# A change to a kernel

A Trainium2 kernel in Tile. Each change is traced through the code before it is run; then its result is given, and at the end why.

## The inputs

From the reference program:

~~~python
kernel_name = 'mk_decoder_preln_d1_seqx_r4_683c66'
~~~

The reference program's inputs, by name, type and shape:

~~~text
x: float32 [32, 128, 256]
ctx_1024: float32 [32, 128, 256]
L0_attn_Wq: float32 [256, 256]
L0_attn_bq: float32 [256]
L0_attn_Wk: float32 [256, 256]
L0_attn_bk: float32 [256]
L0_attn_Wv: float32 [256, 256]
L0_attn_bv: float32 [256]
L0_attn_Wo: float32 [256, 256]
L0_attn_bo: float32 [256]
L0_xattn_Wq: float32 [256, 256]
L0_xattn_Wk: float32 [256, 256]
L0_xattn_Wv: float32 [256, 256]
L0_ffn_w1_w: float32 [1024, 256]
L0_ffn_w1_s: float32 [1024]
L0_ffn_w2_w: float32 [1024, 256]
L0_ffn_w2_s: float32 [1024]
L0_ffn_h1_w: float32 [1024, 1024]
L0_ffn_h1_s: float32 [1024]
L0_ffn_h2_w: float32 [1024, 1024]
L0_ffn_h2_s: float32 [1024]
L0_ffn_w3_w: float32 [256, 1024]
L0_ffn_w3_s: float32 [256]
~~~

## The kernel

This version passes the check below.

~~~python
from contextlib import ExitStack
import concourse.bass as bass
import concourse.tile as tile
from concourse import mybir
from concourse.bass import ts
from concourse.masks import make_identity, make_upper_triangular
from concourse._compat import with_exitstack
F32 = mybir.dt.float32
AF = mybir.ActivationFunctionType
ALU = mybir.AluOpType
AX = mybir.AxisListType
PSUM = bass.MemoryType.PSUM
P = 128
B, S, D = 32, 128, 256
H, HD = 16, 16
HID = 1024
DC = D // P
HC = HID // P
NB = 4
TB = NB * S
NBLK = B // NB
G = 4
VW = HD + 1
LN_EPS = 1e-5
ATTN_EPS = 1e-6
QK_SCALE = 0.25
@with_exitstack
def decoder_block_kernel(
    ctx: ExitStack,
    tc: tile.TileContext,
    x: bass.AP,
    ctxT: bass.AP,
    wattn: bass.AP,
    w1T: bass.AP,
    w2T: bass.AP,
    h1T: bass.AP,
    h2T: bass.AP,
    w3T: bass.AP,
    cols: bass.AP,
    rows: bass.AP,
    out: bass.AP,
):
    nc = tc.nc
    const = ctx.enter_context(tc.tile_pool(name="const", bufs=1))
    xpool = ctx.enter_context(tc.tile_pool(name="xpool", bufs=1))
    small = ctx.enter_context(tc.tile_pool(name="small", bufs=4))
    ln = ctx.enter_context(tc.tile_pool(name="ln", bufs=2))
    ident = const.tile([P, P], F32, name="ident")
    make_identity(nc, ident)
    causal = const.tile([P, P], F32, name="causal")
    make_upper_triangular(nc, causal, val=1.0, diag=True)
    eps = const.tile([P, 1], F32, name="eps")
    nc.gpsimd.memset(eps, LN_EPS)
    col = const.tile([P, cols.shape[1]], F32, name="col")
    nc.scalar.dma_start(out=col, in_=cols)
    C_PAR, C_PARS, C_BQ, C_BK, C_W1, C_W2, C_H1, C_H2 = 0, 2, 4, 6, 8, 16, 24, 32
    row = const.tile([P, 3, D], F32, name="row")
    nc.scalar.dma_start(out=row, in_=rows.partition_broadcast(P))
    xs = [xpool.tile([P, NB, D], F32, tag=f"x{n}", name=f"x{n}") for n in range(NBLK)]
    w1 = const.tile([P, DC, HID], F32, name="w1")
    w2 = const.tile([P, DC, HID], F32, name="w2")
    h1 = const.tile([P, HC, HID], F32, name="h1")
    def batch(b):
        return xs[b // NB][:, b % NB, :]
    def stats(mv, b):
        st = small.tile([P, 6], F32, tag="st", name="st")
        nc.vector.bn_stats(out=st, in_=batch(b))
        nc.vector.bn_aggr(out=mv[:, b, :], in_=st)
    def inverse_deviation(mv, rstd, b0, b1):
        nc.scalar.activation(rstd[:, b0:b1], mv[:, b0:b1, 1], AF.Sqrt, bias=eps)
        nc.vector.reciprocal(rstd[:, b0:b1], rstd[:, b0:b1])
    def normed_transposed(ps, mv, rstd, blk):
        xnT = ln.tile([P, DC, TB], F32, tag="xnT", name="xnT")
        xns = []
        for j in range(NB):
            b = blk * NB + j
            xn = ln.tile([P, D], F32, tag="xn", name="xn", bufs=6)
            nc.vector.tensor_scalar(
                xn, batch(b), mv[:, b, 0:1], rstd[:, b : b + 1], ALU.subtract, ALU.mult
            )
            xns.append(xn)
        for c in range(DC):
            pt = ps.tile([P, TB], F32, tag="mm", name="pt")
            for j in range(NB):
                nc.tensor.transpose(pt[:, ts(j, S)], xns[j][:, ts(c, P)], ident)
            nc.scalar.copy(xnT[:, c, :], pt)
        return xnT
    def project(ps, w, src, c):
        pp = ps.tile([P, TB], F32, tag="mm", name="pp")
        for d in range(DC):
            nc.tensor.matmul(
                pp, lhsT=w[:, d, ts(c, P)], rhs=src[:, d, :], start=(d == 0), stop=(d == DC - 1)
            )
        return pp
    def token_major(ps, w, src, j):
        pp = ps.tile([P, TB], F32, tag="mm", name="pv")
        for d in range(DC):
            nc.tensor.matmul(
                pp[:, :D], lhsT=src[:, d, ts(j, S)], rhs=w[:, d, :], start=(d == 0), stop=(d == DC - 1)
            )
        return pp[:, :D]
    def slot(h):
        c, g, e = h // 8, (h % 8) // 2, h % 2
        return g, 2 * c + e
    mv1 = const.tile([P, B, 2], F32, name="mv1")
    rstd1 = const.tile([P, B], F32, name="rstd1")
    mv2 = const.tile([P, B, 2], F32, name="mv2")
    rstd2 = const.tile([P, B], F32, name="rstd2")
    mv3 = const.tile([P, B, 2], F32, name="mv3")
    rstd3 = const.tile([P, B], F32, name="rstd3")
    with tc.tile_pool(name="wa", bufs=1) as wa, tc.tile_pool(
        name="qk", bufs=2
    ) as qkp, tc.tile_pool(name="att", bufs=2) as att, tc.tile_pool(
        name="ps_mm", bufs=4, space=PSUM
    ) as ps_mm, tc.tile_pool(name="ps_sc", bufs=1, space=PSUM) as ps_sc:
        W = wa.tile([P, 7, DC, D], F32, name="W")
        nc.sync.dma_start(out=xs[0], in_=x[0:NB].rearrange("b s d -> s b d"))
        for n in range(7):
            nc.sync.dma_start(out=W[:, n], in_=wattn[n].rearrange("(c p) o -> p c o", p=P))
            if n + 1 < NBLK:
                nc.sync.dma_start(
                    out=xs[n + 1], in_=x[(n + 1) * NB : (n + 2) * NB].rearrange("b s d -> s b d")
                )
        WQ, WK, WV, WO, XQ, XK, XV = (W[:, n] for n in range(7))
        def values_tile():
            v = att.tile([P, H, VW], F32, tag="v", name="v", bufs=3)
            nc.gpsimd.memset(v[:, :, HD:VW], 1.0)
            return v
        def weighted_values(weights, v):
            po = ps_mm.tile([P, TB], F32, tag="mm", name="po")
            for h in range(H):
                g, k = slot(h)
                nc.tensor.matmul(
                    po[:, h * VW : (h + 1) * VW],
                    lhsT=weights[g][:, k, :],
                    rhs=v[:, h, :],
                    start=True,
                    stop=True,
                )
            return po[:, : H * VW].rearrange("p (h w) -> p h w", w=VW)
        def divided(po, add):
            rden = small.tile([P, H], F32, tag="rden", name="rden")
            if add:
                nc.vector.tensor_scalar(rden, po[:, :, HD], add, None, ALU.add)
                nc.vector.reciprocal(rden, rden)
            else:
                nc.vector.reciprocal(rden, po[:, :, HD])
            o = att.tile([P, D], F32, tag="o", name="o", bufs=3)
            nc.vector.tensor_tensor(
                o.rearrange("p (h e) -> p h e", e=HD),
                po[:, :, 0:HD],
                rden.unsqueeze(2).to_broadcast([P, H, HD]),
                ALU.mult,
            )
            return o
        for b in range(NB):
            stats(mv1, b)
        inverse_deviation(mv1, rstd1, 0, NB)
        for b in range(NB, B):
            stats(mv1, b)
        inverse_deviation(mv1, rstd1, NB, B)
        def elu_plus_one(pp, bias):
            e = att.tile([P, TB], F32, tag="e", name="e")
            nc.scalar.activation(e, pp, AF.Exp, bias=bias)
            r = att.tile([P, TB], F32, tag="r", name="r")
            nc.scalar.activation(r, pp, AF.Relu, bias=bias)
            return e, r
        def finish_linear(b, weights, v):
            o = divided(weighted_values(weights, v), ATTN_EPS)
            pt = ps_mm.tile([P, TB], F32, tag="mm", name="pot")
            for c in range(DC):
                nc.tensor.transpose(pt[:, ts(c, P)], o[:, ts(c, P)], ident)
            oT = att.tile([P, DC, S], F32, tag="oT", name="oT")
            nc.scalar.copy(oT.rearrange("p c s -> p (c s)"), pt[:, : DC * S])
            nc.gpsimd.tensor_tensor(batch(b), batch(b), row[:, 1, :], ALU.add)
            nc.vector.tensor_tensor(batch(b), token_major(ps_mm, WO, oT, 0), batch(b), ALU.add)
            stats(mv2, b)
        pending = None
        for blk in range(NBLK):
            xnT = normed_transposed(ps_mm, mv1, rstd1, blk)
            kT = qkp.tile([P, DC, TB], F32, tag="a", name="kT")
            q2 = qkp.tile([P, DC, 2, TB], F32, tag="a2", name="q2")
            for c in range(DC):
                e, r = elu_plus_one(project(ps_mm, WK, xnT, c), col[:, C_BK + c : C_BK + c + 1])
                nc.vector.scalar_tensor_tensor(kT[:, c, :], e, 1.0, r, ALU.min, ALU.add)
                e, r = elu_plus_one(project(ps_mm, WQ, xnT, c), col[:, C_BQ + c : C_BQ + c + 1])
                nc.vector.scalar_tensor_tensor(r, e, 1.0, r, ALU.min, ALU.add)
                for par in range(2):
                    nc.vector.tensor_scalar(
                        q2[:, c, par, :], r, col[:, C_PAR + par : C_PAR + par + 1], None, ALU.mult
                    )
            for j in range(NB):
                b = blk * NB + j
                v = values_tile()
                nc.vector.tensor_tensor(
                    v[:, :, 0:HD],
                    token_major(ps_mm, WV, xnT, j).rearrange("p (h e) -> p h e", e=HD),
                    row[:, 0, :].rearrange("p (h e) -> p h e", e=HD),
                    ALU.add,
                )
                weights = []
                for g in range(G):
                    sc = ps_sc.tile([P, 4, S], F32, tag=f"sc{g}", name=f"sc{g}")
                    for c in range(DC):
                        nc.tensor.matmul(
                            sc[:, 2 * c : 2 * c + 2, :],
                            lhsT=kT[32 * g : 32 * g + 32, c, ts(j, S)],
                            rhs=q2[32 * g : 32 * g + 32, c, :, ts(j, S)],
                            start=True,
                            stop=True,
                        )
                    at = att.tile([P, 4, S], F32, tag="at", name="at", bufs=8)
                    nc.vector.tensor_tensor(
                        at, sc, causal.unsqueeze(1).to_broadcast([P, 4, S]), ALU.mult
                    )
                    weights.append(at)
                if pending is not None:
                    finish_linear(*pending)
                pending = (b, weights, v)
        finish_linear(*pending)
        inverse_deviation(mv2, rstd2, 0, B)
        nc.sync.dma_start(out=w1, in_=w1T.rearrange("(c p) o -> p c o", p=P))
        nc.sync.dma_start(out=w2, in_=w2T.rearrange("(c p) o -> p c o", p=P))
        nc.sync.dma_start(out=h1, in_=h1T.rearrange("(c p) o -> p c o", p=P))
        def finish_softmax(b, weights, v):
            o = divided(weighted_values(weights, v), None)
            nc.gpsimd.tensor_tensor(batch(b), batch(b), o, ALU.add)
            stats(mv3, b)
        pending = None
        for blk in range(NBLK):
            cT = att.tile([P, DC, TB], F32, tag="cT", name="cT")
            nc.sync.dma_start(out=cT, in_=ctxT[:, ts(blk, TB)].rearrange("(c p) t -> p c t", p=P))
            k2 = qkp.tile([P, DC, 2, TB], F32, tag="a2", name="k2")
            for c in range(DC):
                pk = project(ps_mm, XK, cT, c)
                for par in range(2):
                    nc.scalar.activation(
                        k2[:, c, par, :], pk, AF.Copy, scale=col[:, C_PARS + par : C_PARS + par + 1]
                    )
            xnT = normed_transposed(ps_mm, mv2, rstd2, blk)
            qT = qkp.tile([P, DC, TB], F32, tag="a", name="qT")
            for c in range(DC):
                nc.scalar.copy(qT[:, c, :], project(ps_mm, XQ, xnT, c))
            for j in range(NB):
                b = blk * NB + j
                v = values_tile()
                nc.vector.tensor_copy(
                    v[:, :, 0:HD], token_major(ps_mm, XV, cT, j).rearrange("p (h e) -> p h e", e=HD)
                )
                weights = []
                for g in range(G):
                    sc = ps_sc.tile([P, 4, S], F32, tag=f"sc{g}", name=f"sx{g}")
                    for c in range(DC):
                        nc.tensor.matmul(
                            sc[:, 2 * c : 2 * c + 2, :],
                            lhsT=qT[32 * g : 32 * g + 32, c, ts(j, S)],
                            rhs=k2[32 * g : 32 * g + 32, c, :, ts(j, S)],
                            start=True,
                            stop=True,
                        )
                    mx = small.tile([P, 4], F32, tag="mx", name="mx")
                    nc.vector.tensor_reduce(mx, sc, AX.X, ALU.max)
                    pr = att.tile([P, 4, S], F32, tag="pr", name="pr", bufs=4)
                    nc.vector.tensor_tensor(
                        pr, sc, mx.unsqueeze(2).to_broadcast([P, 4, S]), ALU.subtract
                    )
                    nc.scalar.activation(pr, pr, AF.Exp)
                    pt = ps_mm.tile([P, 4, S], F32, tag="mm", name="ppt")
                    for k in range(4):
                        nc.tensor.transpose(pt[:, k, :], pr[:, k, :], ident)
                    at = att.tile([P, 4, S], F32, tag="at", name="prT", bufs=8)
                    nc.scalar.copy(at, pt)
                    weights.append(at)
                if pending is not None:
                    finish_softmax(*pending)
                pending = (b, weights, v)
        finish_softmax(*pending)
        inverse_deviation(mv3, rstd3, 0, B)
    with tc.tile_pool(name="wf", bufs=1) as wf, tc.tile_pool(
        name="hid", bufs=2
    ) as hid, tc.tile_pool(name="ps_f", bufs=8, space=PSUM) as ps_f:
        h2 = wf.tile([P, HC, HID], F32, name="h2")
        nc.sync.dma_start(out=h2, in_=h2T.rearrange("(c p) o -> p c o", p=P))
        w3 = wf.tile([P, HC, D], F32, name="w3")
        nc.sync.dma_start(out=w3, in_=w3T.rearrange("(c p) o -> p c o", p=P))
        def hidden(w, src, c):
            pp = ps_f.tile([P, TB], F32, tag="mm", name="ph")
            for k in range(HC):
                nc.tensor.matmul(
                    pp, lhsT=w[:, k, ts(c, P)], rhs=src[k], start=(k == 0), stop=(k == HC - 1)
                )
            return pp
        def gelu_layer(w, src, c_scale):
            res = []
            for c in range(HC):
                t = hid.tile([P, TB], F32, tag="h", name="hg", bufs=26)
                nc.scalar.activation(
                    t, hidden(w, src, c), AF.Gelu, scale=col[:, c_scale + c : c_scale + c + 1]
                )
                res.append(t)
            return res
        for blk in range(NBLK):
            xnT = normed_transposed(ps_f, mv3, rstd3, blk)
            h = []
            for c in range(HC):
                sil = hid.tile([P, TB], F32, tag="sil", name="sil", bufs=3)
                nc.scalar.activation(
                    sil, project(ps_f, w1, xnT, c), AF.Silu, scale=col[:, C_W1 + c : C_W1 + c + 1]
                )
                t = hid.tile([P, TB], F32, tag="h", name="hs", bufs=26)
                nc.vector.scalar_tensor_tensor(
                    t, project(ps_f, w2, xnT, c), col[:, C_W2 + c : C_W2 + c + 1], sil, ALU.mult, ALU.mult
                )
                h.append(t)
            h = gelu_layer(h1, h, C_H1)
            h = gelu_layer(h2, h, C_H2)
            for j in range(NB):
                b = blk * NB + j
                py = ps_f.tile([P, TB], F32, tag="mm", name="py")
                for k in range(HC):
                    nc.tensor.matmul(
                        py[:, :D],
                        lhsT=h[k][:, ts(j, S)],
                        rhs=w3[:, k, :],
                        start=(k == 0),
                        stop=(k == HC - 1),
                    )
                y = hid.tile([P, D], F32, tag="y", name="y", bufs=3)
                nc.vector.tensor_tensor(y, py[:, :D], row[:, 2, :], ALU.mult)
                nc.gpsimd.tensor_tensor(y, y, batch(b), ALU.add)
                nc.sync.dma_start(out=out[b], in_=y)
def kernel(**inputs):
    import numpy as np
    import concourse.bacc as bacc
    from concourse.bass_utils import run_bass_kernel_spmd as run
    a = {k: np.asarray(v) for k, v in inputs.items()}
    def columns(v):
        return v.reshape(-1, P).T
    odd = (np.arange(P) // HD) % 2
    parity = np.stack([1 - odd, odd], axis=1).astype(np.float32)
    scaled_parity = np.where(parity > 0, np.float32(QK_SCALE), np.float32(0))
    arrays = {
        "x": a["x"],
        "ctxT": a["ctx_1024"].reshape(B * S, D).T,
        "wattn": np.stack(
            [
                a[n].T
                for n in (
                    "L0_attn_Wq", "L0_attn_Wk", "L0_attn_Wv", "L0_attn_Wo",
                    "L0_xattn_Wq", "L0_xattn_Wk", "L0_xattn_Wv",
                )
            ]
        ),
        "w1T": a["L0_ffn_w1_w"].T,
        "w2T": a["L0_ffn_w2_w"].T,
        "h1T": a["L0_ffn_h1_w"].T,
        "h2T": a["L0_ffn_h2_w"].T,
        "w3T": a["L0_ffn_w3_w"].T,
        "cols": np.concatenate(
            [parity, scaled_parity]
            + [
                columns(a[n])
                for n in (
                    "L0_attn_bq", "L0_attn_bk",
                    "L0_ffn_w1_s", "L0_ffn_w2_s", "L0_ffn_h1_s", "L0_ffn_h2_s",
                )
            ],
            axis=1,
        ),
        "rows": np.stack([a["L0_attn_bv"], a["L0_attn_bo"], a["L0_ffn_w3_s"]]),
    }
    nc = bacc.Bacc("TRN2", target_bir_lowering=False, num_devices=1)
    ins, args = {}, []
    for name, v in arrays.items():
        v = np.ascontiguousarray(v)
        ins[f"in_{name}_dram"] = v
        args.append(
            nc.dram_tensor(f"in_{name}_dram", v.shape, mybir.dt.from_np(v.dtype), kind="ExternalInput").ap()
        )
    args.append(nc.dram_tensor("out_0_dram", (B, S, D), F32, kind="ExternalOutput").ap())
    with tile.TileContext(nc) as tc:
        decoder_block_kernel(tc, *args)
    r = run(nc, [ins], core_ids=[0])
    return r.results[0]["out_0_dram"]
~~~

## The check

Each version is built for the chip and then run in the instruction-level simulator with its race detector on. The run must end, and the outputs must be finite and agree with the reference within bounds. A version can fail by a data race, a semaphore race, a deadlock, NaN or inf, wrong values, a read of memory that it has not written, or a refusal by the build. The simulator fills memory that was never written with NaN and refuses most reads of bytes that still belong to an earlier tile. Tile gives a tile its slot at its first write; tiles of one tag take their slots in the order in which the code first writes them, while other ready work may be reordered; a deadlock over slots is found when the kernel is built.

## Change 1, to the kernel above

~~~diff
--- before.py
+++ after.py
@@ -6,6 +6,7 @@
 from concourse.masks import make_identity, make_upper_triangular
 from concourse._compat import with_exitstack
 F32 = mybir.dt.float32
+F32R = mybir.dt.float32r
 AF = mybir.ActivationFunctionType
 ALU = mybir.AluOpType
 AX = mybir.AxisListType
@@ -23,6 +24,11 @@
 VW = HD + 1
 LN_EPS = 1e-5
 ATTN_EPS = 1e-6
+FFN_SLICES = (
+    [(m, k, HID) for m in (0, 1) for k in range(DC)]
+    + [(m, k, HID) for m in (2, 3) for k in range(HC)]
+    + [(4, k, D) for k in range(HC)]
+)
 QK_SCALE = 0.25
 @with_exitstack
 def decoder_block_kernel(
@@ -44,7 +50,6 @@
     const = ctx.enter_context(tc.tile_pool(name="const", bufs=1))
     xpool = ctx.enter_context(tc.tile_pool(name="xpool", bufs=1))
     small = ctx.enter_context(tc.tile_pool(name="small", bufs=4))
-    ln = ctx.enter_context(tc.tile_pool(name="ln", bufs=2))
     ident = const.tile([P, P], F32, name="ident")
     make_identity(nc, ident)
     causal = const.tile([P, P], F32, name="causal")
@@ -57,9 +62,6 @@
     row = const.tile([P, 3, D], F32, name="row")
     nc.scalar.dma_start(out=row, in_=rows.partition_broadcast(P))
     xs = [xpool.tile([P, NB, D], F32, tag=f"x{n}", name=f"x{n}") for n in range(NBLK)]
-    w1 = const.tile([P, DC, HID], F32, name="w1")
-    w2 = const.tile([P, DC, HID], F32, name="w2")
-    h1 = const.tile([P, HC, HID], F32, name="h1")
     def batch(b):
         return xs[b // NB][:, b % NB, :]
     def stats(mv, b):
@@ -69,21 +71,26 @@
     def inverse_deviation(mv, rstd, b0, b1):
         nc.scalar.activation(rstd[:, b0:b1], mv[:, b0:b1, 1], AF.Sqrt, bias=eps)
         nc.vector.reciprocal(rstd[:, b0:b1], rstd[:, b0:b1])
-    def normed_transposed(ps, mv, rstd, blk):
-        xnT = ln.tile([P, DC, TB], F32, tag="xnT", name="xnT")
+    def normed(ln, mv, rstd, blk):
         xns = []
         for j in range(NB):
             b = blk * NB + j
-            xn = ln.tile([P, D], F32, tag="xn", name="xn", bufs=6)
+            xn = ln.tile([P, D], F32, tag="xn", name="xn", bufs=4)
             nc.vector.tensor_scalar(
                 xn, batch(b), mv[:, b, 0:1], rstd[:, b : b + 1], ALU.subtract, ALU.mult
             )
             xns.append(xn)
+        return xns
+    def transposed(ps, xns, c):
+        pt = ps.tile([P, TB], F32, tag="mm", name="pt")
+        for j in range(NB):
+            nc.tensor.transpose(pt[:, ts(j, S)], xns[j][:, ts(c, P)], ident)
+        return pt
+    def normed_transposed(ps, ln, mv, rstd, blk):
+        xnT = ln.tile([P, DC, TB], F32, tag="xnT", name="xnT")
+        xns = normed(ln, mv, rstd, blk)
         for c in range(DC):
-            pt = ps.tile([P, TB], F32, tag="mm", name="pt")
-            for j in range(NB):
-                nc.tensor.transpose(pt[:, ts(j, S)], xns[j][:, ts(c, P)], ident)
-            nc.scalar.copy(xnT[:, c, :], pt)
+            nc.scalar.copy(xnT[:, c, :], transposed(ps, xns, c))
         return xnT
     def project(ps, w, src, c):
         pp = ps.tile([P, TB], F32, tag="mm", name="pp")
@@ -108,7 +115,26 @@
     rstd2 = const.tile([P, B], F32, name="rstd2")
     mv3 = const.tile([P, B, 2], F32, name="mv3")
     rstd3 = const.tile([P, B], F32, name="rstd3")
-    with tc.tile_pool(name="wa", bufs=1) as wa, tc.tile_pool(
+    W1, W2, H1 = (
+        const.tile([P, w.shape[0] // P, w.shape[1]], F32R, name=n)
+        for n, w in (("W1", w1T), ("W2", w2T), ("H1", h1T))
+    )
+    flags = const.tile([P, len(FFN_SLICES)], F32, name="flags")
+    def load_exact(stages, n, dst):
+        which, k, width = FFN_SLICES[n]
+        stage = stages.tile([P, HID], F32, tag="stage", name="stage")
+        nc.sync.dma_start(
+            out=stage[:, :width], in_=(w1T, w2T, h1T, h2T, w3T)[which][ts(k, P), :]
+        )
+        high = dst[:, k, :]
+        nc.gpsimd.tensor_copy(high, stage[:, :width])
+        nc.vector.scalar_tensor_tensor(
+            stage[:, :width], stage[:, :width], 1.0, high.bitcast(F32), ALU.mult, ALU.not_equal,
+            accum_out=flags[:, n : n + 1],
+        )
+    with tc.tile_pool(name="wa", bufs=1) as wa, tc.tile_pool(name="ln", bufs=2) as ln, tc.tile_pool(
+        name="stages", bufs=2
+    ) as stages, tc.tile_pool(
         name="qk", bufs=2
     ) as qkp, tc.tile_pool(name="att", bufs=2) as att, tc.tile_pool(
         name="ps_mm", bufs=4, space=PSUM
@@ -177,7 +203,7 @@
             stats(mv2, b)
         pending = None
         for blk in range(NBLK):
-            xnT = normed_transposed(ps_mm, mv1, rstd1, blk)
+            xnT = normed_transposed(ps_mm, ln, mv1, rstd1, blk)
             kT = qkp.tile([P, DC, TB], F32, tag="a", name="kT")
             q2 = qkp.tile([P, DC, 2, TB], F32, tag="a2", name="q2")
             for c in range(DC):
@@ -219,9 +245,9 @@
                 pending = (b, weights, v)
         finish_linear(*pending)
         inverse_deviation(mv2, rstd2, 0, B)
-        nc.sync.dma_start(out=w1, in_=w1T.rearrange("(c p) o -> p c o", p=P))
-        nc.sync.dma_start(out=w2, in_=w2T.rearrange("(c p) o -> p c o", p=P))
-        nc.sync.dma_start(out=h1, in_=h1T.rearrange("(c p) o -> p c o", p=P))
+        for n, (which, _, _) in enumerate(FFN_SLICES):
+            if which <= 2:
+                load_exact(stages, n, (W1, W2, H1)[which])
         def finish_softmax(b, weights, v):
             o = divided(weighted_values(weights, v), None)
             nc.gpsimd.tensor_tensor(batch(b), batch(b), o, ALU.add)
@@ -237,7 +263,7 @@
                     nc.scalar.activation(
                         k2[:, c, par, :], pk, AF.Copy, scale=col[:, C_PARS + par : C_PARS + par + 1]
                     )
-            xnT = normed_transposed(ps_mm, mv2, rstd2, blk)
+            xnT = normed_transposed(ps_mm, ln, mv2, rstd2, blk)
             qT = qkp.tile([P, DC, TB], F32, tag="a", name="qT")
             for c in range(DC):
                 nc.scalar.copy(qT[:, c, :], project(ps_mm, XQ, xnT, c))
@@ -276,56 +302,141 @@
                 pending = (b, weights, v)
         finish_softmax(*pending)
         inverse_deviation(mv3, rstd3, 0, B)
-    with tc.tile_pool(name="wf", bufs=1) as wf, tc.tile_pool(
-        name="hid", bufs=2
-    ) as hid, tc.tile_pool(name="ps_f", bufs=8, space=PSUM) as ps_f:
-        h2 = wf.tile([P, HC, HID], F32, name="h2")
-        nc.sync.dma_start(out=h2, in_=h2T.rearrange("(c p) o -> p c o", p=P))
-        w3 = wf.tile([P, HC, D], F32, name="w3")
-        nc.sync.dma_start(out=w3, in_=w3T.rearrange("(c p) o -> p c o", p=P))
+    with tc.tile_pool(name="wf", bufs=1) as wf, ExitStack() as ctx2:
+        H2 = wf.tile([P, HC, HID], F32R, name="H2")
+        W3 = wf.tile([P, HC, D], F32R, name="W3")
+        with tc.tile_pool(name="stages2", bufs=4) as stages:
+            for n, (which, _, _) in enumerate(FFN_SLICES):
+                if which > 2:
+                    load_exact(stages, n, (H2, W3)[which - 3])
+        hid = ctx2.enter_context(tc.tile_pool(name="hid", bufs=2, reuse_waits="tile"))
+        ps_f = ctx2.enter_context(tc.tile_pool(name="ps_f", bufs=8, space=PSUM))
+        def split(t, name, engine=nc.gpsimd):
+            high = hid.tile([P, TB], F32R, tag="high", name=f"{name}h", bufs=16)
+            low = hid.tile([P, TB], F32R, tag="low", name=f"{name}l", bufs=16)
+            (engine.copy if engine is nc.scalar else engine.tensor_copy)(high, t)
+            nc.vector.tensor_tensor(low, t, high.bitcast(F32), ALU.subtract)
+            return high, low
         def hidden(w, src, c):
             pp = ps_f.tile([P, TB], F32, tag="mm", name="ph")
-            for k in range(HC):
-                nc.tensor.matmul(
-                    pp, lhsT=w[:, k, ts(c, P)], rhs=src[k], start=(k == 0), stop=(k == HC - 1)
-                )
+            for k, parts in enumerate(src):
+                for part in range(2):
+                    nc.tensor.matmul(
+                        pp,
+                        lhsT=w[:, k, ts(c, P)],
+                        rhs=parts[part],
+                        start=(k == 0 and part == 0),
+                        stop=(k == len(src) - 1 and part == 1),
+                    )
             return pp
         def gelu_layer(w, src, c_scale):
             res = []
             for c in range(HC):
-                t = hid.tile([P, TB], F32, tag="h", name="hg", bufs=26)
+                t = hid.tile([P, TB], F32, tag="h", name="hg", bufs=3)
                 nc.scalar.activation(
                     t, hidden(w, src, c), AF.Gelu, scale=col[:, c_scale + c : c_scale + c + 1]
                 )
-                res.append(t)
+                res.append(split(t, "g"))
             return res
         for blk in range(NBLK):
-            xnT = normed_transposed(ps_f, mv3, rstd3, blk)
+            xns = normed(hid, mv3, rstd3, blk)
+            xs3 = [split(transposed(ps_f, xns, c), "x", nc.scalar) for c in range(DC)]
             h = []
             for c in range(HC):
-                sil = hid.tile([P, TB], F32, tag="sil", name="sil", bufs=3)
+                sil = hid.tile([P, TB], F32, tag="sil", name="sil", bufs=2)
                 nc.scalar.activation(
-                    sil, project(ps_f, w1, xnT, c), AF.Silu, scale=col[:, C_W1 + c : C_W1 + c + 1]
-                )
-                t = hid.tile([P, TB], F32, tag="h", name="hs", bufs=26)
+                    sil, hidden(W1, xs3, c), AF.Silu, scale=col[:, C_W1 + c : C_W1 + c + 1]
+                )
+                t = hid.tile([P, TB], F32, tag="h", name="hs", bufs=3)
                 nc.vector.scalar_tensor_tensor(
-                    t, project(ps_f, w2, xnT, c), col[:, C_W2 + c : C_W2 + c + 1], sil, ALU.mult, ALU.mult
-                )
-                h.append(t)
-            h = gelu_layer(h1, h, C_H1)
-            h = gelu_layer(h2, h, C_H2)
+                    t, hidden(W2, xs3, c), col[:, C_W2 + c : C_W2 + c + 1], sil, ALU.mult, ALU.mult
+                )
+                h.append(split(t, "s"))
+            h = gelu_layer(H1, h, C_H1)
+            h = gelu_layer(H2, h, C_H2)
             for j in range(NB):
                 b = blk * NB + j
                 py = ps_f.tile([P, TB], F32, tag="mm", name="py")
                 for k in range(HC):
+                    for part in range(2):
+                        nc.tensor.matmul(
+                            py[:, :D],
+                            lhsT=h[k][part][:, ts(j, S)],
+                            rhs=W3[:, k, :],
+                            start=(k == 0 and part == 0),
+                            stop=(k == HC - 1 and part == 1),
+                        )
+                y = hid.tile([P, D], F32, tag="y", name="y", bufs=2)
+                nc.vector.tensor_tensor(y, py[:, :D], row[:, 2, :], ALU.mult)
+                nc.gpsimd.tensor_tensor(y, y, batch(b), ALU.add)
+                nc.sync.dma_start(out=out[b], in_=y)
+        count = small.tile([P, 1], F32, tag="count", name="count", bufs=1)
+        nc.vector.tensor_reduce(count, flags, AX.X, ALU.add)
+        ones = small.tile([P, 1], F32, tag="ones", name="ones", bufs=1)
+        nc.gpsimd.memset(ones, 1.0)
+        pc = ps_f.tile([P, TB], F32, tag="mm", name="pc")
+        nc.tensor.matmul(pc[0:1, 0:1], lhsT=count, rhs=ones, start=True, stop=True)
+        inexact = const.tile([1, 1], mybir.dt.int32, name="inexact")
+        nc.vector.tensor_scalar(inexact, pc[0:1, 0:1], 0.0, None, ALU.is_gt)
+    n_inexact = nc.values_load(
+        inexact[0:1, 0:1], min_val=0, max_val=1, skip_runtime_bounds_check_because="it is 0 or 1"
+    )
+    with tc.If(n_inexact > 0):
+        with tc.tile_pool(name="wg", bufs=1) as wg, tc.tile_pool(name="hig", bufs=2) as hig, tc.tile_pool(
+            name="ps_g", bufs=8, space=PSUM
+        ) as ps_g:
+            full = []
+            for w in (w1T, w2T, h1T, h2T, w3T):
+                t = wg.tile([P, w.shape[0] // P, w.shape[1]], F32, name=f"G{len(full)}")
+                nc.sync.dma_start(out=t, in_=w.rearrange("(c p) o -> p c o", p=P))
+                full.append(t)
+            def product(w, src, c):
+                pp = ps_g.tile([P, TB], F32, tag="mm", name="pg")
+                for k, t in enumerate(src):
                     nc.tensor.matmul(
-                        py[:, :D],
-                        lhsT=h[k][:, ts(j, S)],
-                        rhs=w3[:, k, :],
-                        start=(k == 0),
-                        stop=(k == HC - 1),
-                    )
-                y = hid.tile([P, D], F32, tag="y", name="y", bufs=3)
+                        pp[:, :S], lhsT=w[:, k, ts(c, P)], rhs=t, start=(k == 0), stop=(k == len(src) - 1)
+                    )
+                return pp[:, :S]
+            def layer(make):
+                res = []
+                for c in range(HC):
+                    t = hig.tile([P, S], F32, tag="gh", name="gh", bufs=20)
+                    make(t, c)
+                    res.append(t)
+                return res
+            for b in range(B):
+                xn = hig.tile([P, D], F32, tag="xn", name="gxn")
+                nc.vector.tensor_scalar(
+                    xn, batch(b), mv3[:, b, 0:1], rstd3[:, b : b + 1], ALU.subtract, ALU.mult
+                )
+                h = []
+                for c in range(DC):
+                    pt = ps_g.tile([P, TB], F32, tag="mm", name="gpt")
+                    nc.tensor.transpose(pt[:, :S], xn[:, ts(c, P)], ident)
+                    t = hig.tile([P, S], F32, tag="xT", name="gxT", bufs=4)
+                    nc.scalar.copy(t, pt[:, :S])
+                    h.append(t)
+                def gated(t, c):
+                    sil = hig.tile([P, S], F32, tag="gs", name="gs")
+                    nc.scalar.activation(
+                        sil, product(full[0], h, c), AF.Silu, scale=col[:, C_W1 + c : C_W1 + c + 1]
+                    )
+                    nc.vector.scalar_tensor_tensor(
+                        t, product(full[1], h, c), col[:, C_W2 + c : C_W2 + c + 1], sil, ALU.mult, ALU.mult
+                    )
+                h = layer(gated)
+                for w, c_scale in ((full[2], C_H1), (full[3], C_H2)):
+                    h = layer(
+                        lambda t, c: nc.scalar.activation(
+                            t, product(w, h, c), AF.Gelu, scale=col[:, c_scale + c : c_scale + c + 1]
+                        )
+                    )
+                py = ps_g.tile([P, TB], F32, tag="mm", name="pgy")
+                for k in range(HC):
+                    nc.tensor.matmul(
+                        py[:, :D], lhsT=h[k], rhs=full[4][:, k, :], start=(k == 0), stop=(k == HC - 1)
+                    )
+                y = hig.tile([P, D], F32, tag="gy", name="gy")
                 nc.vector.tensor_tensor(y, py[:, :D], row[:, 2, :], ALU.mult)
                 nc.gpsimd.tensor_tensor(y, y, batch(b), ALU.add)
                 nc.sync.dma_start(out=out[b], in_=y)
~~~

### Trace

1. The diff, in order.
 - Adds `F32R` and `FFN_SLICES`: 4 + 16 + 8 = 28 entries.
 - Drops the outer `ln` pool and the F32 tiles `w1`, `w2`, `h1`.
 - Splits `normed_transposed` into `normed` (tag `xn`, bufs 4) and `transposed` (PSUM tag `mm`).
 - Adds const tiles `W1`, `W2`, `H1` (F32R), `flags` [128, 28], and `load_exact` (tag `stage`).
 - Opens `ln` and `stages` (bufs 2) in the attention scope.
 - Replaces three weight DMAs by 12 `load_exact` calls.
 - FFN: `H2`, `W3` in F32R, a closed pool `stages2` (bufs 4), pools `hid` and `ps_f`, `split` tiles (tags `high`, `low`, 16 each), two matmuls per k.
 - Adds `count`, `ones`, `pc`, `inexact`, `values_load`, and a `tc.If` with full F32 recomputation.

2. Does SBUF hold the attention scope? Const: ident 512, causal 512, eps 32, col 40·4 = 160, row 3072, mv 3·256, rstd 3·128, W1+W2+H1 49152, flags 128, inexact 32, giving 54752. xpool 8·4096 = 32768. small: st 128, rden 256, mx 128, count 32, ones 32, giving 576. Base 88096. Scope: wa 14336, ln 8192 + 4096, stages 8192, qk 8192 + 16384, att 49344 (v 3264, o 3072, e+r 8192, oT 2048, at 16384, cT 8192, pr 8192), giving 108736. Total 196832, against 208 KiB = 212992, which the Trainium skill's SBUF page gives as usable. It fits.

3. The FFN scope: wf 32768 + 8192 = 40960. hid: high 16·2048 = 32768, low 32768, h 3·2048 = 6144, sil 4096, xn 4096, y 2048, giving 81920. Total 88096 + 40960 + 81920 = 210976. The margin is 2016 bytes: tight, but under the limit. `stages2` (16384) has closed before `hid` opens, so it is not added. The fallback scope: wg 8192·2 + 32768·2 + 8192 = 90112, hig 2048 + 10240 + 2048 + 1024 + 2048 = 17408; small by comparison.

4. PSUM: attention has 4 `mm` plus sc0..sc3, 8 banks. `ps_f` has 8, opened after those close; `ps_g` has 8, after `ps_f` closes with `ctx2`. Each matmul output is at most 512 fp32, one bank. `pc` uses tag `mm`, so there is no ninth bank.

5. `load_exact`, n = 0: the DMA writes `stage[:, :1024]`; `nc.gpsimd.tensor_copy(high, ...)` rounds into `W1[:, 0, :]`; the vector op computes (stage·1.0) != high, overwrites stage at the same positions, and sums into `flags[:, 0:1]`. All operands are SBUF, so GpSimd touches no PSUM. Could the vector overwrite race with the GpSimd read of stage? The written range overlaps the read range, and the vector op also reads `high`, which the copy produces; the copy must finish first. n = 2 takes a stage slot again after n = 0's comparison. The last width-256 slices (n = 20..27) write and read only `[:, :width]`, so no unwritten column is read.

6. Does every flag column get written? n = 0..11 have which ≤ 2: entries 0-3 for m 0 and 1, 4-11 for m = 2. n = 12..27 are m 3 and 4, taken by `which > 2` and `(H2, W3)[which - 3]`. All 28 columns are covered before `tensor_reduce(count, flags, ...)`.

7. Can the 12 stage loads block `cT` on the sync queue? Each later load waits on an earlier slice's comparison, which needs only its DMA and GpSimd copy. Neither depends on `cT`, so this delays but makes no cycle. k runs over W1, W2 0..1 and H1 0..7, filling every third-dimension row later matmuls read.

8. `xn` with bufs 4 in attention: one block has exactly four live, and both c passes read all four through transposes into PSUM. Block 1's first xn waits for block 0's transposes, which need xn tiles already written and free `mm` banks. There is no fifth live xn, which closes the smaller count.

9. The 16 slots of `high` and `low` could be short. Block 0: xs3 takes 2, the gated layer 8, total 10. H1's outputs take 6 free slots, then 2 need xs3's, whose last reads are in `hidden(W2, xs3, 7)`, before H1's layer. At the end of H1: 8 sources + 8 outputs = 16. H2's first output needs a gated-layer slot; H1's last `hidden` was issued before it and needs none of H2. Block 1's xs3 takes dead H1-output slots; 6 more serve the next gated layer, and its last 2 wait for the `py` loop, which is written earlier. Block 7 repeats. No cycle. Tag `h` with 3: t is consumed by its two split readers at once. `sil` 2 and `y` 2 likewise hold.

10. `split` from PSUM: `transposed` gives `pt`, ScalarE copies to SBUF F32R, VectorE subtracts with one PSUM input and one SBUF input; the PSUM page forbids only two PSUM tensors. The two engines read the same bank, but the subtraction reads `high`, so it follows the copy. `gpsimd` is used only where `t` is SBUF.

11. Values: `hidden` starts at k = 0, part 0 and stops at the last k, part 1, so (high + low)·W accumulates in one group. `len(src)` is 2 for xs3 and 8 elsewhere, matching w's dims. Both operands are F32R, each written by a rounding compute instruction and never by a DMA. In `py`, lhsT is each part and rhs `W3`, also F32R. Weights that do not survive rounding set flags and take the fallback, so the result does not rest on an assumption about weights.

12. The decision: count [128,1] times ones [128,1] gives one sum in `pc[0:1, 0:1]`; `is_gt` writes 0 or 1 as int32 to an SBUF tile in `const`, still alive at `values_load`. Late creation in `const` resembles late first writes of `small` tags. The internals of `values_load`, its keyword, and `reuse_waits="tile"` are not printed; nothing shown contradicts them.

13. The fallback: `gh` bufs 20 against 16 live; `xT` 4 against 2 live. The lambda and `gated` are called inside `layer` before `h` is rebound, so they see the old sources. `product` uses F32 on both sides, N = 128. Its five `wg` tiles carry distinct names G0..G4, and W1, W2, H1 are named distinctly as well; were tags taken from the variable `t`, five live tiles would share one slot. The explicit names point to separate tags, though that rule is not spelled out for a named tile. It rewrites `out[b]` inside a block scheduled as a unit, with the same final formula.

14. Weighing: no certain fault was found. The riskiest new accesses are the same-bank reads of `pt` in `split`, closed by `nc.vector.tensor_tensor(low, t, high.bitcast(F32), ALU.subtract)` depending on the copy, and the recycled `high` slots, closed by the count in step 9. Residual risk lies with the builder: the 2016-byte margin, default tags and the conditional. A pass is forecast.

Verdict before the run: it passes the check (chance of passing: 73 in 100).

### Result

The version passed the check. It also gave the right result on a Trainium2 chip.

## Why change 1 passed

A near version was refused by the build:

~~~text
ValueError: Not enough space for pool "hig" with 58 kb per partition, max_allocated=0 in MemoryType.SB. There was 33.8125 kb per partition left
  Pool allocated at kernel.py:385
  line 487, in kernel: decoder_block_kernel(tc, *args)
~~~

From that version to this one:

~~~diff
--- before.py
+++ after.py
@@ -383,56 +383,62 @@
     )
     with tc.If(n_inexact > 0):
-        with tc.tile_pool(name="wg", bufs=1) as wg, tc.tile_pool(
-            name="hig", bufs=2
-        ) as hig, tc.tile_pool(name="ps_g", bufs=8, space=PSUM) as ps_g:
-            G1, G2, GH1, GH2, G3 = (
-                wg.tile([P, w.shape[0] // P, w.shape[1]], F32, name=n)
-                for n, w in (("G1", w1T), ("G2", w2T), ("GH1", h1T), ("GH2", h2T), ("G3", w3T))
-            )
-            for t, w in ((G1, w1T), (G2, w2T), (GH1, h1T), (GH2, h2T), (G3, w3T)):
+        with tc.tile_pool(name="wg", bufs=1) as wg, tc.tile_pool(name="hig", bufs=2) as hig, tc.tile_pool(
+            name="ps_g", bufs=8, space=PSUM
+        ) as ps_g:
+            full = []
+            for w in (w1T, w2T, h1T, h2T, w3T):
+                t = wg.tile([P, w.shape[0] // P, w.shape[1]], F32, name=f"G{len(full)}")
                 nc.sync.dma_start(out=t, in_=w.rearrange("(c p) o -> p c o", p=P))
-            for blk in range(NBLK):
-                xnT = normed_transposed(ps_g, hig, mv3, rstd3, blk)
-                h = [xnT[:, c, :] for c in range(DC)]
-                def plain(w, src, c):
-                    pp = ps_g.tile([P, TB], F32, tag="mm", name="pg")
-                    for k, t in enumerate(src):
-                        nc.tensor.matmul(
-                            pp, lhsT=w[:, k, ts(c, P)], rhs=t, start=(k == 0), stop=(k == len(src) - 1)
-                        )
-                    return pp
+                full.append(t)
+            def product(w, src, c):
+                pp = ps_g.tile([P, TB], F32, tag="mm", name="pg")
+                for k, t in enumerate(src):
+                    nc.tensor.matmul(
+                        pp[:, :S], lhsT=w[:, k, ts(c, P)], rhs=t, start=(k == 0), stop=(k == len(src) - 1)
+                    )
+                return pp[:, :S]
+            def layer(make):
                 res = []
                 for c in range(HC):
-                    sil = hig.tile([P, TB], F32, tag="gs", name="gs")
+                    t = hig.tile([P, S], F32, tag="gh", name="gh", bufs=20)
+                    make(t, c)
+                    res.append(t)
+                return res
+            for b in range(B):
+                xn = hig.tile([P, D], F32, tag="xn", name="gxn")
+                nc.vector.tensor_scalar(
+                    xn, batch(b), mv3[:, b, 0:1], rstd3[:, b : b + 1], ALU.subtract, ALU.mult
+                )
+                h = []
+                for c in range(DC):
+                    pt = ps_g.tile([P, TB], F32, tag="mm", name="gpt")
+                    nc.tensor.transpose(pt[:, :S], xn[:, ts(c, P)], ident)
+                    t = hig.tile([P, S], F32, tag="xT", name="gxT", bufs=4)
+                    nc.scalar.copy(t, pt[:, :S])
+                    h.append(t)
+                def gated(t, c):
+                    sil = hig.tile([P, S], F32, tag="gs", name="gs")
                     nc.scalar.activation(
-                        sil, plain(G1, h, c), AF.Silu, scale=col[:, C_W1 + c : C_W1 + c + 1]
-                    )
-                    t = hig.tile([P, TB], F32, tag="gh", name="gh", bufs=20)
+                        sil, product(full[0], h, c), AF.Silu, scale=col[:, C_W1 + c : C_W1 + c + 1]
+                    )
                     nc.vector.scalar_tensor_tensor(
-                        t, plain(G2, h, c), col[:, C_W2 + c : C_W2 + c + 1], sil, ALU.mult, ALU.mult
-                    )
-                    res.append(t)
-                h = res
-                for w, c_scale in ((GH1, C_H1), (GH2, C_H2)):
-                    res = []
-                    for c in range(HC):
-                        t = hig.tile([P, TB], F32, tag="gh", name="gg", bufs=20)
-                        nc.scalar.activation(
-                            t, plain(w, h, c), AF.Gelu, scale=col[:, c_scale + c : c_scale + c + 1]
+                        t, product(full[1], h, c), col[:, C_W2 + c : C_W2 + c + 1], sil, ALU.mult, ALU.mult
+                    )
+                h = layer(gated)
+                for w, c_scale in ((full[2], C_H1), (full[3], C_H2)):
+                    h = layer(
+                        lambda t, c: nc.scalar.activation(
+                            t, product(w, h, c), AF.Gelu, scale=col[:, c_scale + c : c_scale + c + 1]
                         )
-                        res.append(t)
-                    h = res
-                for j in range(NB):
-                    b = blk * NB + j
-                    py = ps_g.tile([P, TB], F32, tag="mm", name="pgy")
-                    for k in range(HC):
-                        nc.tensor.matmul(
-                            py[:, :D], lhsT=h[k][:, ts(j, S)], rhs=G3[:, k, :],
-                            start=(k == 0), stop=(k == HC - 1),
-                        )
-                    y = hig.tile([P, D], F32, tag="gy", name="gy")
-                    nc.vector.tensor_tensor(y, py[:, :D], row[:, 2, :], ALU.mult)
-                    nc.gpsimd.tensor_tensor(y, y, batch(b), ALU.add)
-                    nc.sync.dma_start(out=out[b], in_=y)
+                    )
+                py = ps_g.tile([P, TB], F32, tag="mm", name="pgy")
+                for k in range(HC):
+                    nc.tensor.matmul(
+                        py[:, :D], lhsT=h[k], rhs=full[4][:, k, :], start=(k == 0), stop=(k == HC - 1)
+                    )
+                y = hig.tile([P, D], F32, tag="gy", name="gy")
+                nc.vector.tensor_tensor(y, py[:, :D], row[:, 2, :], ALU.mult)
+                nc.gpsimd.tensor_tensor(y, y, batch(b), ALU.add)
+                nc.sync.dma_start(out=out[b], in_=y)
 def kernel(**inputs):
     import numpy as np
~~~

The near version fails on space in the fallback. When `hig` opens, `wg` already holds all five weights in F32: 8192 + 8192 + 32768 + 32768 + 8192 = 90112 bytes per partition. W1, W2 and H1 also stay live in `const`.

The near `hig` works on four batches at once, with tiles `[P, TB]`. That is `gh` 20·2048 = 40960, `gs` 4096, `xnT` 8192, `xn` 4·1024 = 4096 and `gy` 2048. The sum is 59392 bytes, exactly the message's 58 kb, against 33.8125 kb (34624 bytes) left.

This version loops `for b in range(B)` and allocates `t = hig.tile([P, S], F32, tag="gh", name="gh", bufs=20)`. Its `hig` is 10240 + 1024 + 2048 (`xn`) + 2048 (`xT`) + 2048 (`gy`) = 17408 bytes, or 17 kb, so it fits. The deciding rule is the message's: a pool must fit in what is left per partition, even inside a `tc.If`.

The narrower tiles keep the formula. `product` fills `pp[:, :S]`. At most 16 `gh` tiles are live in 20 slots.

On the fast path, 16 `high` and 16 `low` slots cover 8 sources plus 8 outputs. `load_exact` fills all 28 flags that select the fallback. No output shows whether the fallback branch was taken; its values count as not run.

The trace in hindsight. The forecast was right. Step 3 decided it: 90112 for `wg` and 17408 for `hig` recount exactly, and the near version's message shows that the near version ran out in this scope. In this version the FFN scope has the smaller margin. Step 3's "small by comparison" is false of the fallback scope as a whole: it needs 90112 + 17408 = 107520 bytes against 122880 for the FFN scope, and only its `hig` is small. 

One doubt on space stays. The base of 88096 plus 90112 leaves 34784 of 212992, while the message reports 34624, which is 160 less; the printed lines do not locate those bytes. The FFN margin of 2016 may therefore be smaller, though the build accepted it.

The pass settles that the builder accepts `reuse_waits="tile"`, the `values_load` keyword, the late `inexact` tile and the G0 to G4 tiles made through one variable `t`. Steps 12 and 13 left these to unprinted builder behaviour. Whether the conditional branch executed stays open.

To carry over. When a conditional fallback opens its own weight and work pools, add them to every outer pool still live, because the build needs that space whether or not the branch is taken; tile width times `bufs` decides it.
